# A change to a kernel

A Trainium2 kernel in Tile for eight cores. Each change is traced through the code before it is run; then its result is given, and at the end why.

## The inputs

From the reference program:

~~~python
kernel_name = 'mk_hybrid_d1_jaxref_r8_621e21'
~~~

The reference program's inputs, by name, type and shape, before any split over the cores:

~~~text
L0_attn_a_q: bfloat16 [4, 1024, 128]
L0_attn_a_w_qs: bfloat16 [128, 1024]
L0_attn_a_w_ks: bfloat16 [128, 1024]
L0_attn_a_w_vs: bfloat16 [128, 1024]
L0_attn_a_w_rel_pos_k: bfloat16 [192, 1024]
L0_attn_a_rel_embed_bias: bfloat16 [1, 8, 1, 128]
L0_attn_a_rel_pos_bias: bfloat16 [1, 8, 1, 128]
L0_attn_a_w_out: bfloat16 [1024, 128]
L0_attn_a_b_out: bfloat16 [128]
L0_attn_b_Wq: bfloat16 [128, 128]
L0_attn_b_bq: bfloat16 [128]
L0_attn_b_Wk: bfloat16 [128, 8]
L0_attn_b_bk: bfloat16 [8]
L0_attn_b_Wv: bfloat16 [128, 8]
L0_attn_b_bv: bfloat16 [8]
L0_attn_b_Wo: bfloat16 [128, 128]
L0_attn_b_bo: bfloat16 [128]
L0_ffn_Wg: bfloat16 [8, 128]
L0_ffn_W1: bfloat16 [8, 512, 128]
L0_ffn_b1: bfloat16 [8, 512]
L0_ffn_Wo: bfloat16 [128, 256]
L0_ffn_bo: bfloat16 [128]
~~~

## The kernel

This version passes the check below.

~~~python
import math
import numpy as np
import ml_dtypes
import concourse.bass as bass
from concourse import mybir
BF = mybir.dt.bfloat16
F32 = mybir.dt.float32
U32 = mybir.dt.uint32
I32 = mybir.dt.int32
ALU = mybir.AluOpType
ACTF = mybir.ActivationFunctionType
AX = mybir.AxisListType
CORES = ("core_a", "core_b", "hbm")
UNITS = ((0, 1), (2,), (3,))
UW = 1151
def input_shard_spec():
    return {"L0_attn_a_q": (("core_a", "core_b"), None, None)}
def _features():
    length, n = 1024, 32
    a = np.arange(0, length).astype(np.float64)[:, None]
    half = 2.0 ** np.linspace(3.0, 10.0, n)
    fe = np.exp(-math.log(2.0) / half[None] * a)
    cw = 2.0 ** np.arange(1, n + 1) - 1.0
    fc = (cw[None] > a).astype(np.float64)
    sd = length / (2.0 * n)
    mean = np.linspace(length / n, float(length), n)[None]
    conc = (mean / sd) ** 2
    rate = mean / sd**2
    with np.errstate(divide="ignore"):
        lu = np.where(a > 0, (conc - 1) * np.log(np.maximum(a, 1e-300)), -np.inf) - rate * a
    lnorm = np.vectorize(math.lgamma)(conc) - conc * np.log(rate)
    p = np.exp(lu - lnorm) + 1e-8
    return fe, fc, p / p.max(1, keepdims=True)
def _tables():
    fe, fc, fg = _features()
    v = np.zeros((64, 1024))
    c = np.zeros((96, 64))
    _, _, vt = np.linalg.svd(fe[1:].T, full_matrices=False)
    b = vt[:21]
    s = np.abs(b).max(1, keepdims=True)
    v[0:21, 1:] = b / s
    c[0:32, 0:21] = (fe[1:].T @ b.T) * s[:, 0]
    v[21:30, 1:] = fc[1:, 1:10].T
    c[33:42, 21:30] = np.eye(9)
    v[30, 1:] = 1.0
    c[42:64, 30] = 1.0
    v[31:63, 1:] = fg[1:].T
    c[64:96, 31:63] = np.eye(32)
    v[63, 0] = 1.0
    f0 = np.concatenate([fe[0], fc[0], fg[0]])
    t = np.zeros((128, 2048))
    for col in range(2047):
        d = col - 1023
        if d >= 0:
            t[0:64, col] = v[:, d]
        if d < 0:
            t[64:128, col] = v[:, -d]
    r1 = np.zeros((96, 128))
    r2 = np.zeros((96, 128))
    r1[:, 0:64] = c
    r1[:, 64:128] = c
    r2[:, 0:64] = c
    r2[:, 64:128] = -c
    r1[:, 63] = f0
    r1[:, 127] = f0
    return t, r1, r2
def _bf(a):
    return np.ascontiguousarray(a).astype(ml_dtypes.bfloat16)
class _K:
    pass
def kernel(tc, ins, outs):
    nc = tc.nc
    q_in = ins["L0_attn_a_q"]
    table, r1, r2 = _tables()
    cst = np.zeros((128, 128 + 128 + 128 + 128 + 16 + 8))
    cst[:, 0:128] = np.eye(128)
    cst[0:96, 128:256] = r1
    cst[0:96, 256:384] = r2
    for g in range(4):
        for d in range(8):
            cst[d, 384 + 32 * g + d] = 1.0
    for d in range(8):
        cst[8 + d, 512 + d] = 1.0
    cst[:, 528:536] = np.arange(8)[None]
    tri = (np.arange(128)[:, None] <= np.arange(128)[None]).astype(np.float64)
    masks = np.zeros((2, 128, 2, 128))
    masks[0, :, 0] = tri
    masks[1, :, 0] = 1.0
    masks[1, :, 1] = tri
    cst_d = nc.inline_tensor(_bf(cst), name="cst")
    tab_d = nc.inline_tensor(_bf(table), name="postab")
    msk_d = nc.inline_tensor(_bf(masks), name="masks")
    pid = nc.partition_id()
    par = pid % 2
    bat = pid // 2
    with (
        tc.sbuf_pool(name="wt", bufs=1) as wt,
        tc.sbuf_pool(name="wk", bufs=2) as wk,
        tc.tile_pool(name="dr", bufs=4, space=bass.MemoryType.DRAM) as dr,
    ):
        bal = {"a": 0.0, "d": 0.0}
        phase = {"ps": None, "slots": {}, "turn": {}, "mark": ""}
        def psum_phase(name, slots):
            if phase["ps"] is not None:
                phase["cm"].__exit__(None, None, None)
            phase["cm"] = tc.psum_pool(name=name, bufs=1, reuse_waits="tile")
            phase.update(ps=phase["cm"].__enter__(), slots=slots, turn={})
        def pt_(shape, dt, name, tag):
            banks = phase["slots"][tag]
            if isinstance(banks, int):
                return phase["ps"].tile(shape, dt, name=name, tag=tag, bufs=banks)
            k = phase["turn"].get(tag, 0)
            phase["turn"][tag] = k + 1
            b, bufs = banks[k % len(banks)]
            return phase["ps"].tile(shape, dt, name=name, tag=f"bank{b}_{bufs}_{tag == 'hp'}", bufs=bufs, offset=2048 * b)
        psum_phase("ps0", {"s": 8})
        def pick(n):
            ca, cd = n * 0.833 + 60, n * 1.042 + 70
            if bal["a"] + ca <= bal["d"] + cd:
                bal["a"] += ca
                return "a"
            bal["d"] += cd
            return "d"
        def evac(out, in_, scale=None, bias=None, eng=None):
            n = 1
            for s in in_.shape[1:]:
                n *= s
            e = eng or pick(n)
            if e == "a":
                if bias is None and scale is None:
                    nc.scalar.copy(out, in_)
                else:
                    nc.scalar.activation(
                        out, in_, ACTF.Identity, bias=0.0 if bias is None else bias,
                        scale=1.0 if scale is None else scale,
                    )
            else:
                if bias is None and scale is None:
                    nc.vector.tensor_copy(out, in_)
                elif bias is None:
                    nc.vector.tensor_scalar(out, in_, scale, None, ALU.mult)
                elif scale is None:
                    nc.vector.tensor_scalar(out, in_, bias, None, ALU.add)
                else:
                    nc.vector.tensor_scalar(out, in_, scale, bias, ALU.mult, ALU.add)
        x_k = wt.tile([128, 8, 128], BF, name="x_k")
        nc.sync.dma_start(out=x_k[:], in_=q_in[0].rearrange("(j p) d -> p j d", p=128))
        cst_s = wt.tile([128, 536], BF, name="cst_s")
        nc.scalar.dma_start(out=cst_s[:], in_=cst_d[:, :])
        eye = cst_s[:, 0:128]
        wq = wt.tile([128, 1024], BF, name="wq")
        nc.scalar.dma_start(out=wq[:], in_=ins["L0_attn_a_w_qs"][:, :])
        wkk = wt.tile([128, 1024], BF, name="wkk")
        nc.scalar.dma_start(out=wkk[:], in_=ins["L0_attn_a_w_ks"][:, :])
        wr1 = wt.tile([96, 1024], BF, name="wr1")
        nc.sync.dma_start(out=wr1[:], in_=ins["L0_attn_a_w_rel_pos_k"][0:96, :])
        wr2 = wt.tile([96, 1024], BF, name="wr2")
        nc.sync.dma_start(out=wr2[:], in_=ins["L0_attn_a_w_rel_pos_k"][96:192, :])
        rb = wt.tile([16, 128], BF, name="rb")
        nc.scalar.dma_start(out=rb[0:8, :], in_=ins["L0_attn_a_rel_embed_bias"][0, :, 0, :])
        nc.scalar.dma_start(out=rb[8:16, :], in_=ins["L0_attn_a_rel_pos_bias"][0, :, 0, :])
        tab = wt.tile([128, 1919], BF, name="tab")
        nc.sync.dma_start(out=tab[:], in_=tab_d[:, bass.ds(128 - 128 * par, 1919)])
        wv = wt.tile([128, 1024], BF, name="wv")
        nc.sync.dma_start(out=wv[:], in_=ins["L0_attn_a_w_vs"][:, :])
        wout = wt.tile([128, 8, 128], BF, name="wout")
        nc.sync.dma_start(out=wout[:], in_=ins["L0_attn_a_w_out"][:].rearrange("(h v) d -> v h d", v=128))
        w1 = wt.tile([128, 32, 128], BF, name="w1")
        nc.sync.dma_start(out=w1[:], in_=ins["L0_ffn_W1"][:].rearrange("e (p c) d -> (e p) c d", c=32))
        xn1 = wt.tile([128, 8, 129], BF, name="xn1")
        nc.gpsimd.memset(xn1[:, :, 128:129], 1.0)
        ones8 = wt.tile([8, 128], BF, name="ones8")
        nc.gpsimd.memset(ones8[:], 1.0)
        bqp = wt.tile([128, 4], BF, name="bqp")
        nc.gpsimd.memset(bqp[:], 0.0)
        wqp = wt.tile([128, 4, 4, 32], BF, name="wqp")
        nc.gpsimd.memset(wqp[:], 0.0)
        b1 = wt.tile([128, 32], BF, name="b1")
        nc.gpsimd.dma_start(out=b1[:], in_=ins["L0_ffn_b1"][:].rearrange("e (p c) -> (e p) c", c=32))
        wg = wt.tile([8, 128], BF, name="wg")
        nc.gpsimd.dma_start(out=wg[:], in_=ins["L0_ffn_Wg"][:, :])
        wo = wt.tile([128, 256], BF, name="wo")
        nc.gpsimd.dma_start(out=wo[:], in_=ins["L0_ffn_Wo"][:, :])
        bout = wt.tile([128, 128], BF, name="bout")
        nc.gpsimd.dma_start(out=bout[:], in_=ins["L0_attn_a_b_out"][:].unsqueeze(0).to_broadcast([128, 128]))
        bo = wt.tile([128, 128], BF, name="bo")
        nc.gpsimd.dma_start(out=bo[:], in_=ins["L0_ffn_bo"][:].unsqueeze(0).to_broadcast([128, 128]))
        bwq = wt.tile([128, 128], BF, name="bwq")
        nc.gpsimd.dma_start(out=bwq[:], in_=ins["L0_attn_b_Wq"][:, :])
        bwkv = wt.tile([128, 16], BF, name="bwkv")
        bwo = wt.tile([128, 128], BF, name="bwo")
        nc.gpsimd.dma_start(out=bwo[:], in_=ins["L0_attn_b_Wo"][:, :])
        bbo = wt.tile([128, 128], BF, name="bbo")
        nc.gpsimd.dma_start(out=bbo[:], in_=ins["L0_attn_b_bo"][:].unsqueeze(0).to_broadcast([128, 128]))
        bkv = wt.tile([16, 1], BF, name="bkv")
        with nc.allow_non_contiguous_dma(reason="small operands"):
            nc.gpsimd.dma_start(out=bwkv[:, 0:8], in_=ins["L0_attn_b_Wk"][:, :])
            nc.gpsimd.dma_start(out=bwkv[:, 8:16], in_=ins["L0_attn_b_Wv"][:, :])
            bqv = ins["L0_attn_b_bq"][:].rearrange("(t g d) -> g d t", g=4, d=8)
            for g in range(4):
                nc.gpsimd.dma_start(out=bqp[32 * g : 32 * g + 8, :], in_=bqv[g])
            nc.gpsimd.dma_start(out=bkv[0:8, :], in_=ins["L0_attn_b_bk"][:].unsqueeze(1))
            nc.gpsimd.dma_start(out=bkv[8:16, :], in_=ins["L0_attn_b_bv"][:].unsqueeze(1))
        msk = wt.tile([128, 2, 128], BF, name="msk")
        nc.sync.dma_start(out=msk[:], in_=msk_d[bass.ds(par, 1)].squeeze(0))
        iota8 = wt.tile([128, 8], F32, name="iota8")
        nc.gpsimd.tensor_copy(iota8[:], cst_s[:, 528:536])
        nc.gpsimd.tensor_copy(wqp[:, :, :, 0:8], bwq[:].rearrange("p (t g d) -> p t g d", t=4, g=4))
        bq_s = wt.tile([128, 4], F32, name="bq_s")
        isq8 = 1.0 / math.sqrt(8.0)
        nc.gpsimd.tensor_scalar(bq_s[:], bqp[:], isq8, None, ALU.mult)
        bkv_s = wt.tile([16, 1], F32, name="bkv_s")
        nc.gpsimd.tensor_copy(bkv_s[:], bkv[:])
        def after(later, earlier):
            tc.add_manual_dep(
                later.ins, earlier.ins.name,
                mybir.DependencyInfo(mybir.DependencyClass.NoSync, mybir.DependencyReason.DATA),
                reason="accumulation order in a bank",
            )
        def wk_(shape, dt, name, **kw):
            return wk.tile(shape, dt, name=name + phase["mark"], **kw)
        def rsqrt_dve(rs, v, n):
            ih = wk_([128, 8], I32, name="rq_i")
            a = wk_([128, 8], F32, name="rq_a")
            nc.vector.tensor_scalar(ih[:, 0:n], v.bitcast(I32), 1, None, ALU.logical_shift_right)
            nc.vector.tensor_scalar(rs.bitcast(I32), ih[:, 0:n], -1, 0x5F1FFFF9, ALU.mult, ALU.add)
            for c3, c1 in ((-0.703952253, 1.68191391), (-0.5, 1.5)):
                nc.vector.tensor_tensor(a[:, 0:n], rs, rs, ALU.mult)
                nc.vector.scalar_tensor_tensor(a[:, 0:n], a[:, 0:n], c3, v, ALU.mult, ALU.mult)
                nc.vector.scalar_tensor_tensor(rs, a[:, 0:n], c1, rs, ALU.add, ALU.mult)
        def layernorm(xt, n, out, name):
            st = wk_([128, 8, 6], F32, name="ln_st")
            mv = wk_([128, 8, 2], F32, name="ln_mv")
            rs = wk_([128, 8], F32, name="ln_rs")
            ve = wk_([128, 8], F32, name="ln_ve")
            for i in range(n):
                nc.vector.bn_stats(st[:, i, :], xt[:, i, :])
            for i in range(n):
                nc.vector.bn_aggr(mv[:, i, :], st[:, i, :])
            nc.vector.tensor_scalar(ve[:, 0:n], mv[:, 0:n, 1], 1e-5, None, ALU.add)
            rsqrt_dve(rs[:, 0:n], ve[:, 0:n], n)
            for i in range(n):
                nc.vector.tensor_scalar(
                    out[:, i, :], xt[:, i, :], mv[:, i, 0:1], rs[:, i : i + 1], ALU.subtract, ALU.mult
                )
        def transpose_to(out, xn, n, bias=None, tag="small", eng="d"):
            for j0 in range(0, n, 4):
                m = min(4, n - j0)
                tp = pt_([128, 512], BF, "tp", tag)
                for j in range(m):
                    nc.tensor.transpose(tp[:, j * 128 : (j + 1) * 128], xn[:, j0 + j, :], eye)
                evac(out[:, j0 * 128 : (j0 + m) * 128], tp[:, 0 : m * 128], bias=bias, eng=eng)
        def wtrans(src, name, tag, eng=None):
            dst = wt.tile([128, 8, 128], BF, name=name)
            tp = pt_([128, 1024], BF, "wtp", tag)
            for h in range(8):
                nc.tensor.transpose(tp[:, h * 128 : (h + 1) * 128], src[:, h * 128 : (h + 1) * 128], eye)
            evac(dst[:].rearrange("p h d -> p (h d)"), tp[:], eng=eng)
            return dst
        wqT = wtrans(wq, "wqT", "s", "a")
        wkT = wtrans(wkk, "wkT", "s", "a")
        tp = pt_([128, 16], BF, "rbp", "s")
        nc.tensor.transpose(tp[:], rb[:], eye[0:16, 0:16])
        rbT = wt.tile([128, 16], BF, name="rbT")
        evac(rbT[:], tp[:], eng="a")
        wpmT = wt.tile([128, 8, 128], BF, name="wpmT")
        for h0 in (0, 4):
            tp = pt_([128, 512], F32, "wpp", "s")
            for h in range(4):
                hs = slice((h0 + h) * 128, (h0 + h + 1) * 128)
                o = tp[:, h * 128 : (h + 1) * 128]
                nc.tensor.matmul(o, wr1[:, hs], cst_s[0:96, 128:256], start=True, stop=False)
                nc.tensor.matmul(o, wr2[:, hs], cst_s[0:96, 256:384], start=False, stop=True)
            evac(wpmT[:, h0 : h0 + 4, :].rearrange("p h d -> p (h d)"), tp[:], eng="a")
        scale = 128.0**-0.5
        amat = wt.tile([128, 8, 128], BF, name="amat")
        bmat = wt.tile([128, 8, 128], BF, name="bmat")
        for dst, rhs in ((amat, wkT), (bmat, wpmT)):
            for h0 in (0, 4):
                tp = pt_([128, 512], F32, "abp", "s")
                for h in range(4):
                    nc.tensor.matmul(
                        tp[:, h * 128 : (h + 1) * 128], wqT[:, h0 + h, :], rhs[:, h0 + h, :], start=True, stop=True
                    )
                evac(dst[:, h0 : h0 + 4, :].rearrange("p h d -> p (h d)"), tp[:], scale=scale, eng="a")
        cbp = pt_([128, 16], F32, "cbp", "s")
        for h in range(8):
            nc.tensor.matmul(cbp[:, h : h + 1], wkT[:, h, :], rbT[:, h : h + 1], start=True, stop=True)
            nc.tensor.matmul(cbp[:, 8 + h : 9 + h], wpmT[:, h, :], rbT[:, 8 + h : 9 + h], start=True, stop=True)
        layernorm(x_k, 8, xn1[:, :, 0:128], "k")
        xkT = wt.tile([128, 1024], BF, name="xkT")
        transpose_to(xkT, xn1[:, :, 0:128], 8, tag="s")
        xoT = wt.tile([128, 4, 128], BF, name="xoT")
        xo_inst = nc.vector.tensor_copy(
            xoT[:], xkT[:].rearrange("d (i two m) -> d two i m", two=2, m=128)[:, bass.ds(par, 1)].squeeze(1)
        )
        cb = wt.tile([128, 16], F32, name="cb")
        nc.vector.tensor_copy(cb[:], cbp[:])
        cbb = wt.tile([128, 8], BF, name="cbb")
        nc.vector.tensor_copy(cbb[:], cbp[:, 0:8])
        smx2 = wt.tile([8, 2], F32, name="smx2")
        for c in range(2):
            sp = pt_([8, 512], F32, "shp", "s")
            nc.tensor.matmul(sp[:], cbb[:], xkT[:, c * 512 : (c + 1) * 512], start=True, stop=True)
            nc.vector.reduce_max(smx2[:, c : c + 1], sp[:], axis=AX.X)
        smax = wt.tile([8, 1], F32, name="smax")
        nc.vector.reduce_max(smax[:], smx2[:], axis=AX.X)
        sdg = wt.tile([8, 8], BF, name="sdg")
        nc.vector.tensor_scalar(sdg[:], eye[0:8, 0:8], smax[:, 0:1], -1.0, ALU.mult, ALU.mult)
        tp = pt_([128, 8], F32, "shb", "s")
        nc.tensor.matmul(tp[:], ones8[:], sdg[:], start=True, stop=True)
        nshift = wt.tile([128, 8], F32, name="nshift")
        nc.vector.tensor_copy(nshift[:], tp[:])
        cmat = wt.tile([128, 8, 128], BF, name="cmat")
        w1T = wt.tile([128, 4096], BF, name="w1T")
        woT = wt.tile([128, 2, 128], BF, name="woT")
        wgT = wt.tile([128, 8], BF, name="wgT")
        def late_weights():
            wvT = wtrans(wv, "wvT", "hp")
            for h0 in (0, 4):
                tp = pt_([128, 512], F32, "abp", "hp")
                for h in range(4):
                    nc.tensor.matmul(
                        tp[:, h * 128 : (h + 1) * 128], wvT[:, h0 + h, :], wout[:, h0 + h, :], start=True, stop=True
                    )
                evac(cmat[:, h0 : h0 + 4, :].rearrange("p h d -> p (h d)"), tp[:])
            yield
            rsum = wk_([128, 32], F32, name="rsum", bufs=1)
            beta = wk_([128, 32], F32, name="beta", bufs=1)
            w1s = wk_([128, 32, 128], BF, name="w1s", bufs=1)
            with tc.issue_after(xo_inst.ins):
                for c in range(4):
                    cs = slice(c * 8, c * 8 + 8)
                    nc.vector.reduce_sum(rsum[:, cs], w1[:, cs, :], axis=AX.X)
            nc.gpsimd.tensor_sub(beta[:], b1[:], rsum[:])
            nc.gpsimd.tensor_scalar(beta[:], beta[:], 1.0 / 128.0, None, ALU.mult)
            for c in range(32):
                nc.gpsimd.tensor_scalar(w1s[:, c, :], w1[:, c, :], beta[:, c : c + 1], 1.0, ALU.add, ALU.mult)
            yield
            for c in range(4):
                yield
                yield
                tp = pt_([128, 1024], BF, "w1p", "hp")
                for k in range(8):
                    nc.tensor.transpose(tp[:, k * 128 : (k + 1) * 128], w1s[:, c * 8 + k, :], eye)
                evac(
                    w1T[:].rearrange("d (ea c p) -> d c ea p", ea=16, p=8)[:, c * 8 : c * 8 + 8],
                    tp[:].rearrange("d (c ea p) -> d c ea p", c=8, p=8),
                )
            wo_perm = wk_([128, 2, 16, 8], BF, name="wo_perm", bufs=1)
            nc.gpsimd.tensor_copy(wo_perm[:], wo[:].rearrange("d (p k c) -> d k c p", p=8, k=2))
            tp = pt_([128, 256], BF, "wop", "hp")
            for k in range(2):
                nc.tensor.transpose(tp[:, k * 128 : (k + 1) * 128], wo_perm[:, k].rearrange("d c p -> d (c p)"), eye)
            evac(woT[:].rearrange("p k d -> p (k d)"), tp[:], scale=0.5)
            gs = wk_([8, 1], F32, name="gs", bufs=1)
            with tc.issue_after(xo_inst.ins):
                nc.vector.reduce_sum(gs[:], wg[:], axis=AX.X)
            wgs = wk_([8, 128], BF, name="wgs", bufs=1)
            nc.vector.tensor_scalar(gs[:], gs[:], 1.0 / 128.0, None, ALU.mult)
            nc.vector.tensor_scalar(wgs[:], wg[:], gs[:, 0:1], None, ALU.subtract)
            tp = pt_([128, 8], BF, "wgp", "hp")
            nc.tensor.transpose(tp[:], wgs[:], eye[0:8, 0:8])
            evac(wgT[:], tp[:])
        xres = [wt.tile([128, len(u), 128], F32, name=f"xres{k}") for k, u in enumerate(UNITS)]
        lall = wt.tile([128, 96], F32, name="lall")
        ones = wt.tile([128, 128], BF, name="ones")
        nc.gpsimd.memset(ones[:], 1.0)
        fronts = {}
        yTs = {}
        def a_front(un, h):
            slots = UNITS[un]
            n = len(slots)
            nq = 128 * n
            xo = xoT[:, slots[0] : slots[0] + n, :].rearrange("d s m -> d (s m)")
            zg = pt_([128, 512], F32, "zg", "u")
            nc.tensor.matmul(zg[:, nq : 2 * nq], bmat[:, h, :], xo, start=True, stop=True)
            nc.tensor.matmul(zg[:, 0:nq], amat[:, h, :], xo, start=True, stop=True)
            zT = wk_([128, nq], BF, name=f"zT{n}", bufs=6)
            gT = wk_([128, nq], BF, name=f"gT{n}", bufs=4)
            evac(gT[:], zg[:, nq : 2 * nq], bias=cb[:, 8 + h : 9 + h])
            evac(zT[:], zg[:, 0:nq], bias=cb[:, h : h + 1])
            usk = []
            u_sb = {}
            for s, i in enumerate(slots):
                u_sb[s] = wk_([128, UW], BF, name="u_sb", bufs=6)
                base = 768 - 256 * i
                for c0, c1 in ((0, 384), (384, 768), (768, UW)):
                    up = pt_([128, 512], F32, "up", "u")
                    nc.tensor.matmul(
                        up[:, 0 : c1 - c0], gT[:, s * 128 : (s + 1) * 128], tab[:, base + c0 : base + c1], start=True, stop=True
                    )
                    evac(u_sb[s][:, c0:c1], up[:, 0 : c1 - c0])
            for s in range(n):
                ud = dr.tile([128, UW], BF, name="ud", bufs=10)
                nc.sync.dma_start(out=ud[:], in_=u_sb[s][:])
                uk = wk_([128, 1024], BF, name="uk", bufs=9)
                d = ud[:]
                nc.sync.dma_start(out=uk[:], in_=bass.AP(d.tensor, d.offset + 127, [(UW - 1, 128), (1, 1024)]))
                usk.append(uk)
            fronts[un, h] = (zT, usk)
        def a_back(un, h, safe=False):
            slots = UNITS[un]
            n = len(slots)
            nq = 128 * n
            if h == 0:
                yTs[un] = wk_([128, 8, nq], BF, name=f"yT{un}", bufs=1)
            yT = yTs[un]
            zT, usk = fronts.pop((un, h))
            kpt = 4 // n
            neg = []
            if safe:
                for s in range(n):
                    mx2 = wk_([128, 2], F32, name="s_mx2")
                    for c in range(2):
                        cs = slice(c * 512, (c + 1) * 512)
                        sq = pt_([128, 512], F32, "s_sq", "hp")
                        nc.tensor.matmul(sq[:], zT[:, s * 128 : (s + 1) * 128], xkT[:, cs], start=True, stop=False)
                        nc.tensor.matmul(sq[:], eye, usk[s][:, cs], start=False, stop=True)
                        nc.vector.reduce_max(mx2[:, c : c + 1], sq[:], axis=AX.X)
                    mx1 = wk_([128, 1], F32, name="s_mx1")
                    nc.vector.reduce_max(mx1[:], mx2[:], axis=AX.X)
                    dm = wk_([128, 128], BF, name="s_dm", bufs=4)
                    nc.vector.tensor_scalar(dm[:], eye, mx1[:, 0:1], -1.0, ALU.mult, ALU.mult)
                    neg.append(dm)
            y = pt_([128, n, 256], F32, "y", "y")
            nt = 8 // kpt
            for qd in range(nt):
                st = pt_([128, kpt, nq], F32, "st", "st")
                prev = None
                for k in range(kpt):
                    kb = slice((kpt * qd + k) * 128, (kpt * qd + k + 1) * 128)
                    mm = nc.tensor.matmul(st[:, k, :], xkT[:, kb], zT[:], start=(k == 0), stop=False, skip_group_check=True)
                    if prev is not None:
                        after(mm, prev)
                    prev = mm
                for k in range(kpt):
                    kb = slice((kpt * qd + k) * 128, (kpt * qd + k + 1) * 128)
                    for s in range(n):
                        o = st[:, k, s * 128 : (s + 1) * 128]
                        if safe:
                            nc.tensor.matmul(o, ones[:], neg[s][:], start=False, stop=False, skip_group_check=True)
                        nc.tensor.matmul(
                            o, usk[s][:, kb], eye, start=False, stop=(s == n - 1 and k == kpt - 1), skip_group_check=True
                        )
                pt = wk_([128, kpt, nq], BF, name="pt", bufs=4)
                nc.scalar.activation(pt[:], st[:], ACTF.Exp, bias=0.0 if safe else nshift[:, h : h + 1])
                bal["a"] += 480
                for k in range(kpt):
                    for s in range(n):
                        nc.tensor.matmul(
                            y[:, s, 0:129], pt[:, k, s * 128 : (s + 1) * 128], xn1[:, kpt * qd + k, :],
                            start=(qd == 0 and k == 0 and s == 0), stop=(qd == nt - 1 and k == kpt - 1),
                            skip_group_check=True,
                        )
            ls = lall[:, slots[0] * 8 + h : slots[0] * 8 + h + 8 * (n - 1) + 1 : 8]
            nc.vector.tensor_copy(ls, y[:, :, 128])
            rl = wk_([128, n], F32, name="rl")
            nc.vector.reciprocal(rl[:], ls)
            yn = wk_([128, n, 128], BF, name="yn")
            nc.vector.tensor_tensor(yn[:], y[:, :, 0:128], rl[:].unsqueeze(2).to_broadcast([128, n, 128]), ALU.mult)
            bal["d"] += 180 + 200 * n
            tp = pt_([128, nq], BF, "ytp", "u")
            for s in range(n):
                nc.tensor.transpose(tp[:, s * 128 : (s + 1) * 128], yn[:, s, :], eye)
            evac(yT[:, h, :], tp[:])
        def a_end(un):
            n = len(UNITS[un])
            yT = yTs[un]
            op = pt_([128, n, 128], F32, "op", "u")
            for s in range(n):
                for h in range(8):
                    nc.tensor.matmul(
                        op[:, s, :], yT[:, h, s * 128 : (s + 1) * 128], cmat[:, h, :], start=(h == 0), stop=(h == 7)
                    )
            nc.vector.tensor_tensor(xres[un][:], xres[un][:], op[:], ALU.add)
        def attn_a(look, safe=False):
            todo = [(un, h) for un in range(len(UNITS)) for h in range(8)]
            f = 0
            for t, (un, h) in enumerate(todo):
                while f < len(todo) and sum(len(UNITS[u]) for u, _ in todo[t:f]) < look:
                    a_front(*todo[f])
                    f += 1
                a_back(un, h, safe)
                if h == 7:
                    a_end(un)
                yield un, h
        def ffn(un, last):
            xr = xres[un]
            n = len(UNITS[un])
            xn = wk_([128, n, 128], BF, name="f_xn")
            layernorm(xr, n, xn[:, :, :], "f")
            bal["d"] += 1500 + 700 * n
            yield
            yield
            xT = wk_([128, n * 128], BF, name="f_xT")
            transpose_to(xT, xn[:, :, :], n, bias=1.0)
            yield
            lg = pt_([128, n, 8], F32, "lg", "small")
            for s in range(n):
                nc.tensor.matmul(lg[:, s, :], xT[:, s * 128 : (s + 1) * 128], wgT[:], start=True, stop=True)
            mx = wk_([128, n, 8], F32, name="mx")
            mi = wk_([128, n, 8], U32, name="mi")
            ee = wk_([128, n, 8], F32, name="ee")
            zz = wk_([128, n], F32, name="zz")
            lgs = wk_([128, n, 8], F32, name="lgs")
            nc.vector.tensor_copy(lgs[:], lg[:])
            for s in range(n):
                nc.vector.max(mx[:, s, :], lgs[:, s, :])
            nmx = wk_([128, n], F32, name="nmx")
            nc.vector.tensor_scalar(nmx[:], mx[:, :, 0], -1.0, None, ALU.mult)
            for s in range(n):
                nc.scalar.activation(
                    ee[:, s, :], mx[:, s, :], ACTF.Exp, bias=nmx[:, s : s + 1], accum_out=zz[:, s : s + 1]
                )
                nc.vector.max_index(mi[:, s, :], mx[:, s, :], lgs[:, s, :])
            mif = wk_([128, n, 2], F32, name="mif")
            nc.vector.tensor_copy(mif[:], mi[:, :, 0:2])
            sw = wk_([128, n], F32, name="sw")
            nc.vector.tensor_tensor(sw[:], ee[:, :, 0], ee[:, :, 1], ALU.add)
            den = wk_([128, n], F32, name="den")
            nc.vector.scalar_tensor_tensor(den[:], zz[:], 1e-9, sw[:], ALU.mult, ALU.add)
            cmb = wk_([128, n, 8], F32, name="cmb")
            c2 = wk_([128, n, 8], F32, name="c2")
            dg = wk_([128, n, 8, 128], BF, name="dg", bufs=1)
            for s in range(n):
                nc.vector.tensor_scalar(c2[:, s, :], iota8[:], mif[:, s, 0:1], ee[:, s, 0:1], ALU.is_equal, ALU.mult)
                nc.vector.tensor_scalar(cmb[:, s, :], iota8[:], mif[:, s, 1:2], ee[:, s, 1:2], ALU.is_equal, ALU.mult)
            nc.vector.reciprocal(den[:], den[:])
            nc.vector.tensor_tensor(cmb[:], cmb[:], c2[:], ALU.add)
            wsum = wk_([128, n], F32, name="wsum")
            nc.vector.tensor_tensor(wsum[:], sw[:], den[:], ALU.mult)
            for s in range(n):
                for e in range(8):
                    nc.vector.tensor_scalar(
                        dg[:, s, e, :], eye, cmb[:, s, e : e + 1], den[:, s : s + 1], ALU.mult, ALU.mult
                    )
            for s in range(n):
                bw = wk_([128, 128], F32, name="bw")
                nc.gpsimd.tensor_scalar(bw[:], bo[:], wsum[:, s : s + 1], 0.0, ALU.mult, ALU.add)
                nc.gpsimd.tensor_tensor(xr[:, s, :], xr[:, s, :], bw[:], ALU.add)
            yield
            if last:
                fin = wk_([128, n, 128], BF, name=f"fin{un}", bufs=1)
                fins[un] = fin
            w1v = w1T[:].rearrange("d (e ab c) -> d ab e c", ab=2, c=256)
            bal["d"] += 1500 + 1600 * n
            def up(s, ep):
                ab = [pt_([128, 2, 256], F32, "hh", "half") for _ in range(2)]
                for k in (0, 1):
                    nc.tensor.matmul(
                        ab[k][:], xT[:, s * 128 : (s + 1) * 128], w1v[:, 1 - k, 2 * ep : 2 * ep + 2, :], start=True, stop=True
                    )
                th = wk_([128, 2, 256], BF, name="th", bufs=3)
                nc.scalar.activation(th[:], ab[0][:], ACTF.Tanh, scale=0.5)
                gg = wk_([128, 2, 256], BF, name="gg", bufs=3)
                nc.vector.scalar_tensor_tensor(gg[:], th[:], 1.0, ab[1][:], ALU.add, ALU.mult)
                bal["d"] += 620
                bal["a"] += 490
                return gg
            gg = up(0, 0)
            for s in range(n):
                gc = pt_([128, 2, 128], F32, "gc", "acc")
                for ep in range(4):
                    yield
                    cur = gg
                    if ep < 3 or s + 1 < n:
                        gg = up(s + (ep + 1) // 4, (ep + 1) % 4)
                    for e in range(2):
                        for c in range(2):
                            nc.tensor.matmul(
                                gc[:, c, :], cur[:, e, c * 128 : (c + 1) * 128], dg[:, s, 2 * ep + e, :],
                                start=(ep == 0 and e == 0 and c == 0), stop=(ep == 3 and e == 1),
                                skip_group_check=True,
                            )
                gcs = wk_([128, 2, 128], BF, name="gcs")
                evac(gcs[:], gc[:])
                yield
                outp = pt_([128, 128], F32, "fo", "small")
                for c in range(2):
                    nc.tensor.matmul(outp[:], gcs[:, c, :], woT[:, c, :], start=(c == 0), stop=(c == 1))
                nc.vector.tensor_tensor(fin[:, s, :] if last else xr[:, s, :], xr[:, s, :], outp[:], ALU.add)
            yield
        kT4 = [wt.tile([128, 256], BF, name=f"kT4_{i}") for i in range(4)]
        v1 = [wt.tile([128, 2, 9], BF, name=f"v1_{i}") for i in range(4)]
        for i in range(4):
            nc.gpsimd.memset(v1[i][:], 1.0)
        qTs = {}
        fins = {}
        everys = {}
        def b_proj(un):
            slots = UNITS[un]
            n = len(slots)
            nq = 128 * n
            xn = wk_([128, n, 128], BF, name="f_xn")
            layernorm(xres[un], n, xn[:, :, :], "b")
            bal["d"] += 1500 + 700 * n
            yield
            yield
            xT = wk_([128, nq], BF, name="b_xT")
            transpose_to(xT, xn[:, :, :], n)
            yield
            kp = pt_([16, nq], F32, "kp", "small")
            nc.tensor.matmul(kp[:], bwkv[:], xT[:], start=True, stop=True)
            kv = wk_([16, nq], BF, name="kv")
            nc.vector.tensor_scalar(kv[:], kp[:], bkv_s[:, 0:1], None, ALU.add)
            every = wk_([16, 8, nq], BF, name="every", bufs=1)
            with tc.collective(replica_groups=[list(range(8))], shared_outs=[every[:]], sems=1) as cc:
                (recv,) = cc.sems
                inc = cc.remote_dma_broadcast_einops(every[:], kv[:], remote_sem=recv, repeat="R p f -> S p R f")
                cc.wait_inc(recv, inc, acquire=[every[:]])
            yield
            qT = wt.tile([128, 4, nq], BF, name=f"qT{un}")
            qTs[un] = qT
            for t in range(4):
                qp = pt_([128, nq], F32, "qp", "small")
                nc.tensor.matmul(qp[:], wqp[:, t].rearrange("p g d -> p (g d)"), xT[:], start=True, stop=True)
                evac(qT[:, t, :], qp[:], scale=isq8, bias=bq_s[:, t : t + 1])
            nc.vector.tensor_tensor(
                xres[un][:], xres[un][:], bbo[:].unsqueeze(1).to_broadcast([128, n, 128]), ALU.add
            )
            everys[un] = every
            yield
        def b_kv(un):
            slots = UNITS[un]
            nq = 128 * len(slots)
            every = everys.pop(un)
            kvT = wk_([16, 2 * nq], BF, name="kvT")
            nc.vector.tensor_copy(
                kvT[:].rearrange("c (s p m) -> c p s m", p=2, m=128),
                every[:].rearrange("c (b p) (s m) -> c b p s m", p=2, m=128)[:, bass.ds(bat, 1)].squeeze(1),
            )
            for s, i in enumerate(slots):
                kp2 = pt_([128, 256], F32, "kp2", "small")
                nc.tensor.matmul(kp2[:], cst_s[0:16, 384:512], kvT[:, s * 256 : s * 256 + 256], start=True, stop=True)
                evac(kT4[i][:], kp2[:])
                vp = pt_([128, 2, 8], F32, "vp", "small")
                for k in range(2):
                    c0 = s * 256 + k * 128
                    nc.tensor.matmul(vp[:, k, :], kvT[:, c0 : c0 + 128], cst_s[0:16, 512:520], start=True, stop=True)
                nc.vector.tensor_copy(v1[i][:, :, 0:8], vp[:])
        def b_kv_once(un):
            if un in everys:
                b_kv(un)
        def attn_b(un, safe=False):
            qT = qTs[un]
            for s, i in enumerate(UNITS[un]):
                if safe:
                    b_kv_once(un)
                    neg = b_neg_max(qT, s, i)
                acc = pt_([128, 16, 9], F32, "acc", "acc")
                def scores(j, a):
                    b_kv_once(next(u for u, sl in enumerate(UNITS) if j // 2 in sl))
                    whole = pt_([128, 2, 4, 128], F32, "bst", "hp")
                    st = [whole[:, 0], whole[:, 1]]
                    for g in range(2):
                        r = slice(32 * (2 * a + g), 32 * (2 * a + g) + 8)
                        nc.tensor.matmul(
                            st[g], kT4[j // 2][r, (j % 2) * 128 : (j % 2) * 128 + 128],
                            qT[r, :, s * 128 : (s + 1) * 128], start=True, stop=not safe, skip_group_check=True,
                        )
                    if safe:
                        for g in range(2):
                            nc.tensor.matmul(
                                st[g], ones[:], neg[:, 2 * a + g, :, :], start=False, stop=(j < 2 * i),
                                skip_group_check=True,
                            )
                            if j >= 2 * i:
                                nc.tensor.matmul(
                                    st[g], eye, nmask[:, j - 2 * i, :].unsqueeze(1).to_broadcast([128, 4, 128]),
                                    start=False, stop=True, skip_group_check=True,
                                )
                    pt = wk_([128, 2, 4, 128], BF, name="bpt", bufs=3)
                    nc.scalar.activation(pt[:], whole[:], ACTF.Exp)
                    bal["a"] += 910
                    if j >= 2 * i and not safe:
                        nc.vector.tensor_tensor(
                            pt[:], pt[:], msk[:, j - 2 * i, :].unsqueeze(1).unsqueeze(1).to_broadcast([128, 2, 4, 128]),
                            ALU.mult,
                        )
                        bal["d"] += 600
                    return pt
                pairs = [(j, a) for j in range(2 * i + 2) for a in range(2)]
                nxt = scores(*pairs[0])
                for k, (j, a) in enumerate(pairs):
                    yield
                    pt = nxt
                    if k + 1 < len(pairs):
                        nxt = scores(*pairs[k + 1])
                    for g in range(2):
                        for t in range(4):
                            nc.tensor.matmul(
                                acc[:, 4 * t + 2 * a + g, :], pt[:, g, t, :], v1[j // 2][:, j % 2, :],
                                start=(j == 0 and a == 0 and g == 0 and t == 0), stop=(j == 2 * i + 1),
                                skip_group_check=True,
                            )
                nc.vector.tensor_copy(lall[:, 32 + 16 * i : 48 + 16 * i], acc[:, :, 8])
                rl = wk_([128, 16], F32, name="brl")
                nc.vector.reciprocal(rl[:], acc[:, :, 8])
                at = wk_([128, 16, 8], BF, name="bat")
                nc.vector.tensor_tensor(
                    at[:], acc[:, :, 0:8], rl[:].unsqueeze(2).to_broadcast([128, 16, 8]), ALU.mult
                )
                yield
                tp = pt_([128, 128], BF, "btp", "small")
                nc.tensor.transpose(tp[:], at[:].rearrange("p h d -> p (h d)"), eye)
                aT = wk_([128, 128], BF, name="baT")
                evac(aT[:], tp[:])
                yield
                op = pt_([128, 128], F32, "bop", "small")
                nc.tensor.matmul(op[:], aT[:], bwo[:], start=True, stop=True)
                nc.vector.tensor_tensor(xres[un][:, s, :], xres[un][:, s, :], op[:], ALU.add)
                yield
        def gather(un):
            slots = UNITS[un]
            fin = fins[un]
            n = len(slots)
            allx = wt.tile([128, 8, 128 * n], BF, name=f"allx{un}")
            f2 = fin[:].rearrange("p s d -> p (s d)")
            with tc.collective(replica_groups=[list(range(8))], shared_outs=[allx[:]], sems=1) as cc:
                (recv,) = cc.sems
                inc = cc.remote_dma_broadcast_einops(allx[:], f2, remote_sem=recv, repeat="R p f -> S p R f")
                cc.wait_inc(recv, inc, acquire=[allx[:]])
            for b in range(4):
                dst = outs[0][b].rearrange("(i two m) d -> i m two d", two=2, m=128)
                for s, i in enumerate(slots):
                    nc.sync.dma_start(out=dst[i], in_=allx[:, 2 * b : 2 * b + 2, s * 128 : (s + 1) * 128])
            yield
        def chain(*gens):
            for g in gens:
                yield from g
        def run(g):
            for _ in g:
                pass
        def weave(main, side, per, finish=True):
            acc = 0.0
            for _ in main:
                acc += per
                while acc >= 1.0:
                    next(side, None)
                    acc -= 1.0
            if finish:
                run(side)
        for un, u in enumerate(UNITS):
            n = len(u)
            nc.gpsimd.tensor_tensor(
                xres[un][:],
                x_k[:, 2 * u[0] : 2 * u[0] + 2 * n, :].rearrange("p (s two) d -> p two s d", two=2)[:, bass.ds(par, 1)].squeeze(1),
                bout[:].unsqueeze(1).to_broadcast([128, n, 128]), ALU.add
            )
        def part(g, un):
            for u, h in g:
                yield
                if u == un and h == 7:
                    return
        def urgent(g):
            while True:
                phase.update(slots=URGENT, mark="_u")
                with tc.high_priority(offset=100000):
                    try:
                        next(g)
                    except StopIteration:
                        return
                    finally:
                        phase.update(slots=FILL, mark="")
                yield
        MAIN = {
            "u": ((0, 2),), "st": ((2, 2),), "y": ((4, 1),), "hp": ((5, 1),), "half": ((5, 2),), "acc": ((7, 1),),
            "small": ((7, 1),),
        }
        FILL = {"hp": ((5, 1),), "half": ((5, 2),), "acc": ((7, 1),), "small": ((0, 1),)}
        URGENT = {"hp": ((2, 1),), "half": ((2, 2),), "acc": ((4, 1),), "small": ((1, 1),)}
        psum_phase("ps1", MAIN)
        main = attn_a(6)
        weave(part(main, 0), late_weights(), 1.5)
        fill = chain(
            ffn(0, False), b_proj(0), attn_b(0), ffn(1, False), b_proj(1), ffn(0, True), attn_b(1), gather(0),
            ffn(1, True), gather(1),
        )
        weave(part(main, 1), fill, 2.5, False)
        weave(part(main, 2), fill, 3.0, False)
        phase.update(slots=FILL)
        weave(urgent(chain(ffn(2, False), b_proj(2), attn_b(2))), fill, 1.2, False)
        weave(urgent(ffn(2, True)), fill, 1.5)
        run(urgent(gather(2)))
        phase["cm"].__exit__(None, None, None)
~~~

## The check

Each version is built for the chip and then run in the instruction-level simulator with its race detector on. The run must end, and the outputs must be finite and agree with the reference within bounds. A version can fail by a data race, a semaphore race, a deadlock, NaN or inf, wrong values, a read of memory that it has not written, or a refusal by the build. The simulator fills memory that was never written with NaN and refuses most reads of bytes that still belong to an earlier tile. Tile gives a tile its slot at its first write; tiles of one tag take their slots in the order in which the code first writes them, while other ready work may be reordered; a deadlock over slots is found when the kernel is built.

## Change 1, to the kernel above

~~~diff
--- before.py
+++ after.py
@@ -291,30 +291,19 @@
         xkT = wt.tile([128, 1024], BF, name="xkT")
         transpose_to(xkT, xn1[:, :, 0:128], 8, tag="s")
         xoT = wt.tile([128, 4, 128], BF, name="xoT")
-        xo_inst = nc.vector.tensor_copy(
+        nc.vector.tensor_copy(
             xoT[:], xkT[:].rearrange("d (i two m) -> d two i m", two=2, m=128)[:, bass.ds(par, 1)].squeeze(1)
         )
         cb = wt.tile([128, 16], F32, name="cb")
         nc.vector.tensor_copy(cb[:], cbp[:])
         cbb = wt.tile([128, 8], BF, name="cbb")
         nc.vector.tensor_copy(cbb[:], cbp[:, 0:8])
-        smx2 = wt.tile([8, 2], F32, name="smx2")
-        for c in range(2):
-            sp = pt_([8, 512], F32, "shp", "s")
-            nc.tensor.matmul(sp[:], cbb[:], xkT[:, c * 512 : (c + 1) * 512], start=True, stop=True)
-            nc.vector.reduce_max(smx2[:, c : c + 1], sp[:], axis=AX.X)
-        smax = wt.tile([8, 1], F32, name="smax")
-        nc.vector.reduce_max(smax[:], smx2[:], axis=AX.X)
-        sdg = wt.tile([8, 8], BF, name="sdg")
-        nc.vector.tensor_scalar(sdg[:], eye[0:8, 0:8], smax[:, 0:1], -1.0, ALU.mult, ALU.mult)
-        tp = pt_([128, 8], F32, "shb", "s")
-        nc.tensor.matmul(tp[:], ones8[:], sdg[:], start=True, stop=True)
         nshift = wt.tile([128, 8], F32, name="nshift")
-        nc.vector.tensor_copy(nshift[:], tp[:])
         cmat = wt.tile([128, 8, 128], BF, name="cmat")
         w1T = wt.tile([128, 4096], BF, name="w1T")
         woT = wt.tile([128, 2, 128], BF, name="woT")
         wgT = wt.tile([128, 8], BF, name="wgT")
+        anchor = {}
         def late_weights():
             wvT = wtrans(wv, "wvT", "hp")
             for h0 in (0, 4):
@@ -328,7 +317,7 @@
             rsum = wk_([128, 32], F32, name="rsum", bufs=1)
             beta = wk_([128, 32], F32, name="beta", bufs=1)
             w1s = wk_([128, 32, 128], BF, name="w1s", bufs=1)
-            with tc.issue_after(xo_inst.ins):
+            with tc.issue_after(anchor[0, 0].ins):
                 for c in range(4):
                     cs = slice(c * 8, c * 8 + 8)
                     nc.vector.reduce_sum(rsum[:, cs], w1[:, cs, :], axis=AX.X)
@@ -354,7 +343,7 @@
                 nc.tensor.transpose(tp[:, k * 128 : (k + 1) * 128], wo_perm[:, k].rearrange("d c p -> d (c p)"), eye)
             evac(woT[:].rearrange("p k d -> p (k d)"), tp[:], scale=0.5)
             gs = wk_([8, 1], F32, name="gs", bufs=1)
-            with tc.issue_after(xo_inst.ins):
+            with tc.issue_after(anchor[0, 0].ins):
                 nc.vector.reduce_sum(gs[:], wg[:], axis=AX.X)
             wgs = wk_([8, 128], BF, name="wgs", bufs=1)
             nc.vector.tensor_scalar(gs[:], gs[:], 1.0 / 128.0, None, ALU.mult)
@@ -458,7 +447,7 @@
             rl = wk_([128, n], F32, name="rl")
             nc.vector.reciprocal(rl[:], ls)
             yn = wk_([128, n, 128], BF, name="yn")
-            nc.vector.tensor_tensor(yn[:], y[:, :, 0:128], rl[:].unsqueeze(2).to_broadcast([128, n, 128]), ALU.mult)
+            anchor[un, h] = nc.vector.tensor_tensor(yn[:], y[:, :, 0:128], rl[:].unsqueeze(2).to_broadcast([128, n, 128]), ALU.mult)
             bal["d"] += 180 + 200 * n
             tp = pt_([128, nq], BF, "ytp", "u")
             for s in range(n):
@@ -474,6 +463,19 @@
                         op[:, s, :], yT[:, h, s * 128 : (s + 1) * 128], cmat[:, h, :], start=(h == 0), stop=(h == 7)
                     )
             nc.vector.tensor_tensor(xres[un][:], xres[un][:], op[:], ALU.add)
+        def shift():
+            smx2 = wt.tile([8, 2], F32, name="smx2")
+            for c in range(2):
+                sp = pt_([8, 512], F32, "shp", "st")
+                nc.tensor.matmul(sp[:], cbb[:], xkT[:, c * 512 : (c + 1) * 512], start=True, stop=True)
+                nc.vector.reduce_max(smx2[:, c : c + 1], sp[:], axis=AX.X)
+            smax = wt.tile([8, 1], F32, name="smax")
+            nc.vector.reduce_max(smax[:], smx2[:], axis=AX.X)
+            sdg = wt.tile([8, 8], BF, name="sdg")
+            nc.vector.tensor_scalar(sdg[:], eye[0:8, 0:8], smax[:, 0:1], -1.0, ALU.mult, ALU.mult)
+            tp = pt_([128, 8], F32, "shb", "acc")
+            nc.tensor.matmul(tp[:], ones8[:], sdg[:], start=True, stop=True)
+            nc.vector.tensor_copy(nshift[:], tp[:])
         def attn_a(look, safe=False):
             todo = [(un, h) for un in range(len(UNITS)) for h in range(8)]
             f = 0
@@ -481,6 +483,8 @@
                 while f < len(todo) and sum(len(UNITS[u]) for u, _ in todo[t:f]) < look:
                     a_front(*todo[f])
                     f += 1
+                    if f == 1 and not safe:
+                        shift()
                 a_back(un, h, safe)
                 if h == 7:
                     a_end(un)
@@ -558,6 +562,18 @@
                 bal["d"] += 620
                 bal["a"] += 490
                 return gg
+            def up1(s, e):
+                ab = pt_([128, 2, 256], F32, "hh1", "one")
+                nc.tensor.matmul(ab[:], xT[:, s * 128 : (s + 1) * 128], w1v[:, :, e, :], start=True, stop=True)
+                th = wk_([128, 256], BF, name="th1", bufs=3)
+                nc.scalar.activation(th[:], ab[:, 1], ACTF.Tanh, scale=0.5)
+                gg = wk_([128, 256], BF, name="gg1", bufs=3)
+                nc.vector.scalar_tensor_tensor(gg[:], th[:], 1.0, ab[:, 0], ALU.add, ALU.mult)
+                bal["d"] += 350
+                bal["a"] += 280
+                return gg
+            if "one" in phase["slots"]:
+                up = lambda s, ep: [up1(s, 2 * ep), up1(s, 2 * ep + 1)]
             gg = up(0, 0)
             for s in range(n):
                 gc = pt_([128, 2, 128], F32, "gc", "acc")
@@ -567,9 +583,10 @@
                     if ep < 3 or s + 1 < n:
                         gg = up(s + (ep + 1) // 4, (ep + 1) % 4)
                     for e in range(2):
+                        ge = cur[e] if isinstance(cur, list) else cur[:, e]
                         for c in range(2):
                             nc.tensor.matmul(
-                                gc[:, c, :], cur[:, e, c * 128 : (c + 1) * 128], dg[:, s, 2 * ep + e, :],
+                                gc[:, c, :], ge[:, c * 128 : (c + 1) * 128], dg[:, s, 2 * ep + e, :],
                                 start=(ep == 0 and e == 0 and c == 0), stop=(ep == 3 and e == 1),
                                 skip_group_check=True,
                             )
@@ -631,10 +648,10 @@
                 every[:].rearrange("c (b p) (s m) -> c b p s m", p=2, m=128)[:, bass.ds(bat, 1)].squeeze(1),
             )
             for s, i in enumerate(slots):
-                kp2 = pt_([128, 256], F32, "kp2", "small")
+                kp2 = pt_([128, 256], F32, "kp2", "hp")
                 nc.tensor.matmul(kp2[:], cst_s[0:16, 384:512], kvT[:, s * 256 : s * 256 + 256], start=True, stop=True)
                 evac(kT4[i][:], kp2[:])
-                vp = pt_([128, 2, 8], F32, "vp", "small")
+                vp = pt_([128, 2, 8], F32, "vp", "hp")
                 for k in range(2):
                     c0 = s * 256 + k * 128
                     nc.tensor.matmul(vp[:, k, :], kvT[:, c0 : c0 + 128], cst_s[0:16, 512:520], start=True, stop=True)
@@ -732,6 +749,16 @@
         def run(g):
             for _ in g:
                 pass
+        def both(x, y):
+            live = [x, y]
+            while live:
+                for g in list(live):
+                    try:
+                        next(g)
+                    except StopIteration:
+                        live.remove(g)
+                        continue
+                    yield
         def weave(main, side, per, finish=True):
             acc = 0.0
             for _ in main:
@@ -753,34 +780,40 @@
                 yield
                 if u == un and h == 7:
                     return
-        def urgent(g):
+        def stream(g, slots, mark, offset):
             while True:
-                phase.update(slots=URGENT, mark="_u")
-                with tc.high_priority(offset=100000):
-                    try:
+                old = {k: phase[k] for k in ("slots", "mark")}
+                phase.update(slots=slots, mark=mark)
+                try:
+                    if offset:
+                        with tc.high_priority(offset=offset):
+                            next(g)
+                    else:
                         next(g)
-                    except StopIteration:
-                        return
-                    finally:
-                        phase.update(slots=FILL, mark="")
+                except StopIteration:
+                    return
+                finally:
+                    phase.update(old)
                 yield
         MAIN = {
             "u": ((0, 2),), "st": ((2, 2),), "y": ((4, 1),), "hp": ((5, 1),), "half": ((5, 2),), "acc": ((7, 1),),
             "small": ((7, 1),),
         }
-        FILL = {"hp": ((5, 1),), "half": ((5, 2),), "acc": ((7, 1),), "small": ((0, 1),)}
-        URGENT = {"hp": ((2, 1),), "half": ((2, 2),), "acc": ((4, 1),), "small": ((1, 1),)}
+        A = {"hp": ((2, 1),), "half": ((2, 2),), "acc": ((4, 1),), "small": ((4, 1),)}
+        B = {"hp": ((5, 1),), "half": ((5, 2),), "acc": ((7, 1),), "small": ((7, 1),)}
+        C = {"one": ((0, 1),), "acc": ((1, 1),), "small": ((1, 1),)}
         psum_phase("ps1", MAIN)
         main = attn_a(6)
         weave(part(main, 0), late_weights(), 1.5)
-        fill = chain(
-            ffn(0, False), b_proj(0), attn_b(0), ffn(1, False), b_proj(1), ffn(0, True), attn_b(1), gather(0),
-            ffn(1, True), gather(1),
-        )
-        weave(part(main, 1), fill, 2.5, False)
-        weave(part(main, 2), fill, 3.0, False)
-        phase.update(slots=FILL)
-        weave(urgent(chain(ffn(2, False), b_proj(2), attn_b(2))), fill, 1.2, False)
-        weave(urgent(ffn(2, True)), fill, 1.5)
-        run(urgent(gather(2)))
+        b = stream(chain(ffn(0, False), b_proj(0), ffn(1, False), b_proj(1), attn_b(0)), B, "", 0)
+        weave(part(main, 1), b, 2.5, False)
+        weave(part(main, 2), b, 3.0, False)
+        a = stream(chain(ffn(2, False), b_proj(2)), A, "_a", 100000)
+        weave(a, b, 1.2)
+        b = stream(attn_b(1), B, "", 0)
+        c = stream(chain(ffn(0, True), gather(0), ffn(1, True), gather(1)), C, "_c", 0)
+        weave(stream(attn_b(2), A, "_a", 100000), both(b, c), 2.0, False)
+        run(b)
+        weave(stream(ffn(2, True), A, "_a", 100000), c, 1.5)
+        run(stream(gather(2), A, "_a", 100000))
         phase["cm"].__exit__(None, None, None)
~~~

### Trace

1. Hunks in order.
 - The shift computation leaves the preamble; `nshift` stays declared, `xo_inst` goes, `anchor = {}` arrives.
 - Both `tc.issue_after` lines use `anchor[0, 0].ins`, set by the `yn` multiply in `a_back`.
 - `shift()` uses PSUM tags "st" and "acc" and is called when `f == 1`.
 - `up1` uses tag "one" with `th1`, `gg1` (bufs=3); the `gc` loop picks `ge`.
 - `kp2`, `vp` move from "small" to "hp".
 - `both` and `stream` are added; the slot maps become A (banks 2-4), B (5-7), C (0-1), and the chains are reordered with marks `_a`, `_c`.

2. Shift. Is `nshift` written before its first read? `attn_a` runs `a_front(0,0)`, then `shift()`, then further fronts, then `a_back(0,0)`, whose Exp takes `nshift[:, h : h + 1]`. The write `nc.vector.tensor_copy(nshift[:], tp[:])` is traced earlier. `cbb`, `xkT`, `ones8` are all written in the preamble. The slots are MAIN then: `sp` takes bank2_2_False and `tp` bank7_1_False, both one bank or less. Closed.

3. Anchor. `weave(part(main, 0), late_weights(), 1.5)` first advances main through `a_back(0,0)`, so `anchor[0, 0]` exists before any `next` on the side. Could the edge close a cycle? That `yn` needs `y`, `pt`, `xn1`, `uk`: nothing from `late_weights`. No other use of `xo_inst` remains.

4. `up1` algebra. Old: `ab[k]` uses `w1v[:, 1 - k]`, tanh on `ab[0]` (half 1), multiply by `ab[1]` (half 0). New: `w1v[:, :, e, :]` is [128, 2, 256]; tanh reads `ab[:, 1]`, multiply reads `ab[:, 0]`. Same halves. The output is 512 fp32, one 2 KiB bank, the limit the Trainium skill gives for one matmul. `gc` gets expert `2*ep+e` with `dg[:, s, 2 * ep + e, :]` as before. The test for "one" runs inside the C stream, so C's map is current.

5. `gg1` slots. Are four tiles live with three slots? At ep=0, `cur` is g0, g1 and `up` then makes g2, g3. g3's first write waits for g0. g0's readers are the e=0 `gc` matmuls, traced later, needing only g0, `dg` and the `gc` slot in bank 1. None needs g3. They are ready work that can go first, after which g3 is written. At s=0, ep=3: g9 waits for g6, read by `gc(0)`. At s=1, ep=0: g11 waits for g8, read by `gc(1)`, which waits for `fo(0)` and so for `gc(0)`'s evacuation; neither needs g11. The "one" tile behind g3 is freed in turn. No cycle.

6. "every" has bufs=1 and mark "" for units 0 and 1, and the order is now `b_proj(0), ffn(1), b_proj(1), attn_b(0)`. Does the second broadcast overwrite the first before `b_kv(0)`? The slot is released only after all accessors of the first tile, including the `kvT` copy in `b_kv(0)`. Then does that wait become a cycle? The `kvT` copy needs every(0), `bat` and a free `kvT` slot; none comes from every(1). `b_kv(0)` uses "hp" in banks 5-6, whose earlier occupants come from `ffn(1)`, traced before the broadcast. Slots 0 and 1 of `attn_b(0)` reach j ≤ 3, all unit 0. The remote ready signal is delayed equally on every core. It holds so long as the copy can be placed ahead of the broadcast, which reordering of ready work allows. The internals of `tc.collective` are not printed.

7. acc and small share one tag in A, B and C. Would a small tile inside an open `acc` hang? In `attn_b`, `b_kv_once` runs inside `scores` while `acc` is live; `kp2` and `vp` are now "hp", so they wait only for the previous `bst`, freed by its Exp. `btp` and `bop` come after `acc`'s last reads. In `ffn`, `fo` follows `gcs`. No inversion.

8. Trace order between streams. `ffn(0)` has 15 yields, `b_proj` 5; part 1 gives 8 × 2.5 = 20 steps, so `ffn(1)` begins at step 21, after `a_end(1)`. Part 2 runs 24 steps: 10 + 5, then 9 of `attn_b(0)`. `weave(a, b, 1.2)` finishes `b`, so unit 0's residual is complete before `ffn(0, True)`.

9. In `both`, does `ffn(1, True)` read `xres[1]` before `attn_b(1)` adds to it? `attn_b(1)` has 12 + 3 yields; its add runs in its step 15. c uses 15 steps for `ffn(0, True)`, one for `gather(0)`, and starts `ffn(1, True)` at step 17. Alternation puts b's 15 first. `attn_b(2)` gives 19 × 2 = 38 steps, enough for this. Its ninth score pair calls `b_kv_once(1)` first, under A; `pop` prevents a second copy, and `kT4[2]`, `v1[2]` are written before either reader.

10. `stream` saves and restores slots and mark around each `next`, so main keeps MAIN. Abandoning `both` leaves `b` and `c` usable; `run(b)` then ends at once.

11. PSUM. A, B and C occupy disjoint banks; `bst` is 4096 bytes, at banks 2-3 or 5-6. C overlaps old "u" tiles only, as offset tiles of one pool that Tile tracks.

12. SBUF, bytes per partition: `wt` 76924; `wk` mark "" about 93932 (`uk` 18432, `u_sb` 13812, `w1s` 8192, `yT` 8192, `bpt` 6144); `_a` about 24114; `_c` about 13668 (`dg` 4096, `th1` and `gg1` 1536 each, `f_xn`, `f_xT` 1024 each, `fin` 768, the rest small). The sum is 208638. Rounding tiny tiles to 32 bytes adds about 1500, giving about 210.2 thousand against roughly 212992 (the Trainium skill: about 208 KiB usable). It fits, narrowly.

13. Weighing. No certain fault was found. The riskiest new access is the second `every` broadcast into a single slot, closed by the release after the `kvT` copy, which does not depend on it; next come the SBUF margin and `gg1`. The forecast is a pass, with a slot deadlock at build or a lack of space as the likeliest ways to be wrong.

Verdict before the run: it passes the check (chance of passing: 69 in 100).

### Result

The version passed the check.

## Why change 1 passed

A near version deadlocked:

~~~text
concourse.bass_interp.DeadlockException: Deadlock detected!
Tile kp2_3382 (needed by I-3383, InstMatmult from kernel.py::652) is waiting for a slot of tag 'bank4_1_False' of pool 'ps1' (bufs=1); all of that tag's slots are held by acc_3041.
If the tiles on a line above must be live at the same time, raise bufs= for their tag or give some of them another tag.
If tiles on the same bytes must be live at the same time, give one of them other bytes, for example with offset= or a larger ring window.
Core 0, ins I-3384, InstTensorCopy from kernel.py::139 deadlocked waiting for instruction I-3383, InstMatmult from kernel.py::652 to complete in instruction I-3384
[cut]
~~~

From that version to this one:

~~~diff
--- before.py
+++ after.py
@@ -649,8 +649,8 @@
             )
             for s, i in enumerate(slots):
-                kp2 = pt_([128, 256], F32, "kp2", "small")
+                kp2 = pt_([128, 256], F32, "kp2", "hp")
                 nc.tensor.matmul(kp2[:], cst_s[0:16, 384:512], kvT[:, s * 256 : s * 256 + 256], start=True, stop=True)
                 evac(kT4[i][:], kp2[:])
-                vp = pt_([128, 2, 8], F32, "vp", "small")
+                vp = pt_([128, 2, 8], F32, "vp", "hp")
                 for k in range(2):
                     c0 = s * 256 + k * 128
~~~

The easiest place to break was the PSUM slot for `kp2` and `vp`. In the new maps A and B, "acc" and "small" name one bank with one buffer, hence one tag: A has `"acc": ((4, 1),)` and `"small": ((4, 1),)`. `attn_b` calls `b_kv_once` inside `scores`, in the middle of a series that accumulates into `acc`. In `attn_b(2)` the first `acc` matmul has already been traced when j reaches 4 and 6.

With "small", `kp2` needs the slot that `acc` holds. `acc` is released only after all its matmuls, and those of that j and the next need `kT4` and `v1` from that same `b_kv`. The near run says this: `kp2_3382` waits for 'bank4_1_False', held by `acc_3041`. Bank 4 points to stream A. By the weave, the first such call is likely unit 1's, at j=4.

In this version `kp2 = pt_([128, 256], F32, "kp2", "hp")` and the `vp` line use the tag of `bst`. In `attn_b(2)`, `kp2` waits for the previous `bst`, freed by its Exp; `vp` waits for the evacuation of `kp2`. Neither waits for `acc`.

In the starting kernel, MAIN also shared bank 7, but there `attn_b(0)` calls `b_kv` at j=0, before `acc` is first written. FILL and URGENT kept "small" in banks 0 and 1. The rule comes from the message and the code.

On a chip. No chip run of this version is shown, and a pass in the simulator leaves that open.

The trace in hindsight. The forecast was right. Step 7 decided it: `kp2` and `vp` in "hp" cannot wait for the open `acc`; step 9's order of `b_kv_once(1)` under A fits bank 4 in the near message. Step 7's "wait only for the previous `bst`" is inexact for `vp`, which waits for the evacuation of `kp2`; the conclusion stands. One count is false: step 12, "`wt` 76924". The printed shapes add up to 77224 bytes before padding, so with its other three figures the sum is 208938, still below the usable space of about 208 KiB. The pass settles the doubts over space, the single `every` slot and `gg1` for the build and simulator. Step 6 rested partly on the unprinted internals of `tc.collective`, and step 12 on a guessed padding.

To carry over. When a change remaps PSUM tags so that an accumulator and a helper share a one-buffer slot, check every helper that is called while the accumulator is open. It must not take that slot if the accumulation needs its result to finish.
